# A change to a kernel

A Trainium2 kernel in raw Bass. Each change is traced through the code before it is run; then its result is given, and at the end why.

## The inputs

From the reference program:

~~~python
kernel_name = 'mk_conv_preact_d4_conv_nhwc128_e787d1'
~~~

The reference program's inputs, by name, type and shape:

~~~text
x: float32 [2, 128, 128, 128]
L0_conv_Wq: float32 [128, 128]
L0_conv_bq: float32 [128]
L0_conv_Wk: float32 [128, 128]
L0_conv_bk: float32 [128]
L0_conv_Wv: float32 [128, 128]
L0_conv_bv: float32 [128]
L0_conv_Wp: float32 [128, 128]
L0_conv_bp: float32 [128]
L0_conv_bias_table: float32 [2209, 4]
L1_conv_w1: float32 [128, 128, 16, 2]
L1_conv_w2: float32 [128, 128, 16, 2]
L1_conv_ff_w0: float32 [128, 512]
L1_conv_ff_b0: float32 [512]
L1_conv_ff_w1: float32 [512, 128]
L1_conv_ff_b1: float32 [128]
L1_conv_ln_g: float32 [128]
L1_conv_ln_b: float32 [128]
L2_conv_Wf: float32 [128, 128]
L2_conv_bf: float32 [128]
L2_conv_Wi: float32 [128, 128]
L2_conv_bi: float32 [128]
L2_conv_Wd: float32 [128, 128]
L2_conv_bd: float32 [128]
L2_conv_A_real: float32 [64, 7, 7]
L2_conv_A_imag: float32 [64, 7, 7]
L2_conv_B_real: float32 [64, 7, 7]
L2_conv_B_imag: float32 [64, 7, 7]
L3_conv_W_in: float32 [512, 128]
L3_conv_conv_w: float32 [256, 1, 3, 3]
L3_conv_conv_b: float32 [256]
L3_conv_x_proj_w: float32 [4, 40, 256]
L3_conv_dt_proj_w: float32 [4, 256, 8]
L3_conv_dt_proj_b: float32 [4, 256]
L3_conv_A_logs: float32 [1024, 16]
L3_conv_Ds: float32 [1024]
L3_conv_ln_w: float32 [256]
L3_conv_ln_b: float32 [256]
L3_conv_W_out: float32 [128, 256]
~~~

## The kernel

This version passes the check below. Parts that the changes do not touch are left out, as marked.

~~~python
from contextlib import ExitStack
import numpy as np
import concourse.bass as bass
from concourse import mybir
F32 = mybir.dt.float32
FR = mybir.dt.float32r
BF16 = mybir.dt.bfloat16
ALU = mybir.AluOpType
ACT = mybir.ActivationFunctionType
B, HW, C = 2, 128, 128
L = HW * HW
EPS = 1e-5
class Eng:
    def __init__(self, eng):
        self.eng, self.past = eng, {}
    def wait_ge(self, sem, n):
        if n > self.past.get(sem.name, 0):
            self.eng.wait_ge(sem, n)
            self.past[sem.name] = n
# ... lines 20 to 25 left out
    def sems(self, n):
        return [self.sem() for _ in range(n)]
    def buf(self, name, *shape, dt=F32, parts=128):
        n = int(np.prod(shape))
        t = self.ctx.enter_context(self.nc.sbuf_tensor(f"{self.name}_{name}", [parts, n], dt))
        a = t[:, :]
        if len(shape) == 2:
            a = a.rearrange("p (a b) -> p a b", a=shape[0])
        elif len(shape) == 3:
            a = a.rearrange("p (a b c) -> p a b c", a=shape[0], b=shape[1])
        elif len(shape) == 4:
            a = a.rearrange("p (a b c d) -> p a b c d", a=shape[0], b=shape[1], c=shape[2])
        return a
    def bufs(self, k, name, *shape, dt=F32, parts=128):
        return [self.buf(f"{name}{i}", *shape, dt=dt, parts=parts) for i in range(k)]
# ... lines 41 to 44 left out
        def _(e):
            e.sem_clear(range(nums[0], nums[-1] + 1))
# ... lines 47 to 79 left out
        nc.vector.scalar_tensor_tensor(out=d["nb"], in0=sm[:, 0:2], scalar=-1.0, in1=d["rs"],
                                       op0=ALU.mult, op1=ALU.mult).then_inc(s, 1)
def first_stats(nc, pool, ps, d, I):
    with ExitStack() as ctx:
        ph = Phase(nc, pool, ctx, "st")
# ... lines 85 to 90 left out
            def _(e):
                sp = Eng(e)
                for n in range(8):
                    sp.wait_ge(done, n - 3)
                    e.dma_start(x[n % 4], I["x"][:, n // 4, (n % 4) * 4096:(n % 4 + 1) * 4096]).then_inc(xs[n % 4], 16)
                    if n == 3:
                        for c in ("grp", "ident", "avg"):
                            e.dma_start(d[c], I[c]).then_inc(consts, 16)
            @block.vector
            def _(e):
                v = Eng(e)
                for n in range(8):
                    v.wait_ge(xs[n % 4], 16 * (n // 4 + 1))
                    b, q = n // 4, n % 4
                    for j in range(8):
                        at = (q * 8 + j) * 6
                        t = nc.vector.bn_stats(d["stats"][:, b, at:at + 6], x[q][:, j * 512:(j + 1) * 512])
                    t.then_inc(done, 1)
                v.wait_ge(done, 8)
                norm.aggregate(v, d["stats"])
                norm.on_dve(v)
            @block.tensor
            def _(e):
                pe = Eng(e)
                pe.wait_ge(consts, 48)
                norm.on_pe(pe)
            @block.scalar
            def _(e):
                norm.on_act(Eng(e))
    clear(nc, pool)
NO = 8
def l0_order():
    order = []
# ... lines 124 to 170 left out
    order = l0_order()
    sl_no, sl_end, ends = {}, [], {"a": 0, "v": 0}
    for kind, x in order:
        if kind in ("k", "v", "q", "s0", "s1"):
# ... lines 175 to 183 left out
        ph = Phase(nc, pool, ctx, "l0")
        w3, wp, rel, bv4 = ph.buf("w3", 3, 128), ph.buf("wp", 128), ph.buf("rel", 2, 4, 1024), ph.buf("bv4", 6)
        raw = ph.bufs(NO, "raw", 8, 72)
# ... lines 187 to 193 left out
        slot = [ps[:, 2 * i:2 * i + 2, :] for i in range(2)]
        PTp, Ob = [ps[:, 4 + i, :] for i in range(2)], [ps[:, 6 + i, :] for i in range(2)]
        w_ld, rel_ld, w_ok, b_mm, b_ok = ph.sems(5)
        x_ld, out_st = ph.sems(NO), ph.sems(2)
        x_nrm, sl_mm, sl_act, sl_dve, nm_done, e_done, pt_mm, pt_a, pt_d = ph.sems(9)
# ... lines 199 to 202 left out
            def _(e):
                sp = Eng(e)
                for j, n in enumerate("qkv"):
                    e.dma_start(w3[:, j, :], I["w" + n]).then_inc(w_ld, 16)
                e.dma_start(wp, I["wp"]).then_inc(w_ld, 16)
                e.dma_start(bv4[:, 0:4], I["b0"]).then_inc(w_ld, 16)
                for kind, x in order:
                    if kind == "load":
                        b, hf, o = x // 36, x // 18 % 2, x % 18
                        r0 = 1 if o == 0 else 119 if o == 17 else 8 * o - 8
                        if x >= NO:
                            sp.wait_ge(x_nrm, x - NO + 1)
                            sp.wait_ge(res, 4 * last_row(x - NO) + 4)
                        src = xin[:, b, :].rearrange("p (r c) -> p r c", c=128)
                        e.dma_start(raw[x % NO], src[:, r0:r0 + 8, 56 * hf:56 * hf + 72]).then_inc(x_ld[x % NO], 16)
                        if x == 3:
                            e.dma_start(rel, I["rel"].rearrange("p (a b c) -> p a b c", a=2, b=4)).then_inc(rel_ld, 16)
                    elif kind == "res" and x % 4 == 3:
                        row = x // 4
                        b, hf, wi = row // 16, row // 8 % 2, row % 8
                        sp.wait_ge(res, x + 1)
                        dst = xout[:, b, :].rearrange("p (r c) -> p r c", c=128)
                        e.dma_start(dst[:, wi * 16:wi * 16 + 16, 64 * hf:64 * hf + 64],
                                    outb[row % 2]).then_inc(out_st[row % 2], 16)
                for i in range(2):
                    sp.wait_ge(out_st[i], 16 * 16)
# ... lines 229 to 247 left out
                            t = nc.gpsimd.tensor_scalar(dst, sr, d["rs"][:, b:b + 1], d["nb"][:, b:b + 1], ALU.mult, ALU.add)
# ... lines 249 to 316 left out
                                t = nc.tensor.transpose(PTp[g4][:, g * 128:(g + 1) * 128], Pb[x % 4][:, c:c + 128], d["ident"])
# ... lines 318 to 442 left out
    order, mp_no = [], {}
# ... lines 444 to 450 left out
def layer1(nc, pool, ps, d, I, xin, xout):
    steps, mp_no = l1_steps()
    mp = lambda f, N: 64 * (N // 32) + mp_no[f, N % 32] + 1
    with ExitStack() as ctx:
        ph = Phase(nc, pool, ctx, "l1")
# ... lines 456 to 466 left out
        bank = [ps[:, i, :] for i in range(8)]
        c_ld, w_ld, ff_ld = ph.sems(3)
        x_ld, xr_ld, out_st = ph.sems(4), ph.sems(4), ph.sems(3)
        xa, xv, xt_mm, x_cp, d_mm, f_ev, g_mm, ga, gd, gp_mm, gt_cp, i_mm, i_ev = ph.sems(13)
        h1_mm, h1a, h1v, h2_mm, h2_ev, mp_mm, mp_fr, sq_done, sd_done, y_dv, add, st = ph.sems(12)
        norm = Norm(nc, ph, d, ps)
        with nc.Block() as block:
# ... lines 474 to 506 left out
            def _(e):
                pl = Eng(e)
                for N in range(64):
                    pl.wait_ge(y_dv, 3 * N + 3)
                    pl.wait_ge(xr_ld[N % 4], 16 * (N // 4 + 1))
                    pl.wait_ge(st, N - 2)
                    pl.wait_ge(out_st[N % 3], 16 * (N // 3))
                    nc.gpsimd.tensor_tensor(outr[N % 3], yr[N % 2], xr[N % 4], ALU.add).then_inc(add, 1)
            @block.tensor
            def _(e):
# ... lines 517 to 538 left out
                for b in range(B):
                    for dr in range(2):
                        idx = 2 * b + dr
                        for g in range(32):
                            G = 32 * idx + g
                            need = 4 * b + (4 if dr else g // 8 + 1)
# ... lines 545 to 610 left out
            def _(e):
                act = Eng(e)
                for b in range(B):
                    for q in range(4):
                        act.wait_ge(x_ld[q], 16 * (b + 1))
                        part = xf[:, q * 4096:q * 4096 + 2048]
                        nc.scalar.activation(part, part, ACT.Identity, bias=d["nb"][:, b:b + 1],
                                             scale=d["rs"][:, b:b + 1]).then_inc(xa, 1)
# ... lines 619 to 637 left out
                    for f, n in steps:
                        N = 32 * b + n
                        if f == "f1":
                            for m in range(3):
                                act.wait_ge(h1_mm, 4 * N + m + 1)
                                act.wait_ge(h2_mm, N - 1)
                                nc.scalar.activation(h1r[N % 2][:, m, :], bank[(4 * n + m) % 3], ACT.Relu,
                                                     bias=sm[:, m:m + 1]).then_inc(h1a, 1)
                        elif f == "f2":
# ... lines 647 to 649 left out
                            nc.scalar.activation(h2r[N % 2], bank[3 + n % 2], ACT.Identity,
                                                 bias=sm[:, 4:5]).then_inc(h2_ev, 1)
# ... lines 652 to 667 left out
                        nc.vector.tensor_scalar(part, part, d["rs"][:, b:b + 1], d["nb"][:, b:b + 1], ALU.mult,
                                                ALU.add).then_inc(xv, 1)
# ... lines 670 to 733 left out
def layer2(nc, pool, ps, d, I, xin, xout):
    N = 512
    NC = L // N
    at = lambda names, n, name: len(names) * n + names.index(name) + 1
    A_, E_, P_, V_ = ((lambda n, name, t=t: at(t, n, name)) for t in (L2_ACT, L2_PE, L2_POOL, L2_DVE))
    with ExitStack() as ctx:
        ph = Phase(nc, pool, ctx, "l2")
# ... lines 741 to 749 left out
        bank = [ps[:, i, :] for i in range(8)]
        c_ld, k_cp, pk_mm, pk_cp, act_s, pe_s, dve_s, pool_s, mv_a, mv_mm = ph.sems(10)
        bas_ld, xc_ld, xp_ld, res_ld, out_st = (ph.sems(2) for _ in range(5))
# ... lines 753 to 756 left out
        with nc.Block() as block:
            @block.sync
            def _(e):
                sp = Eng(e)
                def load(n):
                    s, i, sl = sets[n % 2], n % 2, slice(n * N, (n + 1) * N)
                    if n >= 2:
                        sp.wait_ge(dve_s, V_(n - 2, "st1"))
                        sp.wait_ge(pool_s, P_(n - 2, "o"))
                        sp.wait_ge(act_s, A_(n - 2, "xp1"))
                        sp.wait_ge(pe_s, E_(n - 2, "e1"))
                    e.dma_start(s["bas"], I["basis"][:, sl]).then_inc(bas_ld[i], 16)
                    e.dma_start(s["xc"], xin[:, :, sl]).then_inc(xc_ld[i], 16)
                    for o, x in halves(s["xp"], xin, n):
                        e.dma_start(o, x).then_inc(xp_ld[i], 16)
                    for o, x in halves(s["res"], xin, n):
                        e.dma_start(o, x).then_inc(res_ld[i], 16)
                e.dma_start(WG.rearrange("p a b -> p (a b)"), I["wg"]).then_inc(c_ld, 16)
                e.dma_start(bg, I["bg"]).then_inc(c_ld, 16)
                e.dma_start(kern.rearrange("p a b -> p (a b)"), I["kern"]).then_inc(c_ld, 16)
                load(0)
                for n in range(NC):
                    if n + 1 < NC:
                        load(n + 1)
                    sp.wait_ge(pool_s, P_(n, "o"))
                    for o, x in halves(outs[n % 2], xout, n):
                        e.dma_start(x, o).then_inc(out_st[n % 2], 16)
                for i in range(2):
                    sp.wait_ge(out_st[i], 64 * NC // 2)
            @block.tensor
            def _(e):
                pe = Eng(e)
                pe.wait_ge(c_ld, 48)
# ... lines 790 to 797 left out
                for n in range(NC):
                    s, i = sets[n % 2], n % 2
                    pe.wait_ge(bas_ld[i], 16 * (n // 2 + 1))
                    for j, w in enumerate((kern[:, 0, :], nk[:, 0, :], kern[:, 1, :], nk[:, 1, :])):
# ... lines 802 to 804 left out
                        nc.tensor.matmul(bank[j], w, s["bas"], start=True, stop=True).then_inc(pe_s, 1)
# ... lines 806 to 827 left out
            def _(e):
                act = Eng(e)
                for n in range(NC):
# ... lines 831 to 835 left out
                    for b in range(B):
                        nc.scalar.activation(s["xc"][:, b, :], s["xc"][:, b, :], ACT.Identity, bias=d["nb"][:, b:b + 1],
                                             scale=d["rs"][:, b:b + 1]).then_inc(act_s, 1)
                    for j, nm in enumerate(("Ar", "Ai")):
                        act.wait_ge(pe_s, E_(n, nm))
                        nc.scalar.activation(s["q2"][:, j, :], bank[j], ACT.Square).then_inc(act_s, 1)
# ... lines 842 to 844 left out
                    for k, gn in enumerate(("f0", "f1", "g0", "g1")):
                        act.wait_ge(pe_s, E_(n, gn))
                        nc.scalar.activation(s[gn[0]][:, k % 2, :], bank[4 + (6 * n + k) % 4], ACT.Sigmoid,
                                             bias=bg[:, k:k + 1]).then_inc(act_s, 1)
                    for h in range(2):
                        act.wait_ge(pe_s, E_(n, ("e0", "e1")[h]))
                        nc.scalar.activation(s["e"][:, h, :], bank[4 + (6 * n + 4 + h) % 4], ACT.Abs,
                                             bias=bg[:, 4 + h:5 + h]).then_inc(act_s, 1)
# ... lines 853 to 855 left out
                    nc.scalar.activation(s["e"], s["e"], ACT.Exp, scale=-1.0).then_inc(act_s, 1)
                    act.wait_ge(act_s, A_(n, "ex"))
                    nc.scalar.activation(s["e"], s["e"], ACT.Ln, bias=1.0).then_inc(act_s, 1)
                    act.wait_ge(xp_ld[i], 64 * (n // 2 + 1))
                    act.wait_ge(pk_cp, 1)
                    for h in range(2):
                        nc.scalar.activation(s["xp"][:, h, :], s["xp"][:, h, :], ACT.Identity, bias=pk[:, 2 * h + 1:2 * h + 2],
                                             scale=pk[:, 2 * h:2 * h + 1]).then_inc(act_s, 1)
                norm.on_act(act)
            @block.gpsimd
            def _(e):
# ... lines 867 to 871 left out
                for n in range(NC):
# ... lines 873 to 899 left out
                    pl.wait_ge(dve_s, V_(n, "r1"))
# ... lines 901 to 905 left out
            def _(e):
# ... lines 907 to 921 left out
                v.wait_ge(c_ld, 48)
                nc.vector.tensor_copy(nk[0:64, :, :], kern[0:64, 2:4, :])
                nc.vector.tensor_scalar(nk[64:128, :, :], kern[64:128, 2:4, :], -1.0, None, ALU.mult).then_inc(k_cp, 1)
                v.wait_ge(pk_mm, 1)
                nc.vector.tensor_copy(pk, bank[0][:, 0:4]).then_inc(pk_cp, 1)
                nc.vector.tensor_scalar(bg[:, 0:2], bg[:, 0:2], 2.0, None, ALU.add).then_inc(k_cp, 1)
                M, A, S = ALU.mult, ALU.add, ALU.subtract
                for n in range(NC):
# ... lines 930 to 941 left out
                    nc.vector.reciprocal(s["u2"], s["u1"]).then_inc(dve_s, 1)
# ... lines 943 to 974 left out
                    tt(s["m2"], s["m2"], A, s["u2"])
                    tt(s["u3"], s["u1"], M, s["tau"])
                    tt(s["a2"], s["u4"], M, s["u4"])
                    tt(s["a2"], s["a2"], A, s["u4"])
                    ts(s["u2"], s["u5"], -1.0, 1.0, M, A)
                    tt(s["a2"], s["a2"], A, s["u2"])
                    tt(s["b2"], s["u4"], M, s["u5"])
                    tt(s["b2"], s["u2"], S, s["b2"])
                    tt(s["u1"], s["a2"], M, s["u3"])
                    tt(s["u2"], s["a2"], M, s["m2"])
                    tt(s["u2"], s["b2"], S, s["u2"])
                    tt(s["u3"], s["a1"], M, s["u1"])
                    tt(s["u4"], s["u3"], M, s["tau"])
                    tt(s["u5"], s["a1"], M, s["u2"])
                    tt(s["m2"], s["b1"], M, s["u1"])
                    tt(s["u4"], s["u4"], A, s["u5"])
                    tt(s["u4"], s["u4"], A, s["m2"])
                    tt(s["b2"], s["b1"], M, s["u2"])
                    tt(s["u3"], s["u3"], M, s["del"])
                    tt(s["b2"], s["b2"], S, s["u3"])
                    v.wait_ge(pool_s, P_(n, "Mv"))
                    tt(s["w2"], s["w2"], M, s["u4"].unsqueeze(1).broadcast_to([128, 2, N]))
                    v.wait_ge(pool_s, P_(n, "o"))
                    for h in range(2):
                        mine()
                        nc.vector.bn_stats(d["stats"][:, h, n * 6:n * 6 + 6], outs[i][:, h, :]).then_inc(dve_s, 1)
                v.wait_ge(dve_s, V_(NC - 1, "st1"))
                for h in range(2):
                    nc.vector.bn_aggr(mvp[:, h, :], d["stats"][:, h, :]).then_inc(mv_a, 1)
                v.wait_ge(mv_mm, 1)
                for b in range(B):
# ... lines 1006 to 1121 stand in the diff
CHUNKS = [(b, kk, c, n == 0) for b in range(B) for kk in range(4)
          for n, c in enumerate(range(NCH) if kk < 2 else range(NCH - 1, -1, -1))]
NU = 32 * len(CHUNKS)
AHEAD = 9
def on_vector(it, g):
    m = it % 32
    return m in (15, 16) or g == 1 and m % 2 == 1 and m not in (5, 9, 13)
def scan_order():
    prep = {6: "x0", 7: "x1", 9: "ct", 11: "d0", 12: "d1", 13: "d2", 14: "d3", 17: "sp"}
    NC = len(CHUNKS)
    turn = {20: "t0", 21: "t1"}
    order = [("fetch", 0)]
    for k in prep.values():
        order += [(k, 0), (k + "_", 0)]
        if k == "x1":
# ... lines 1137 to 1139 left out
    for s in range(NU + 24):
        n, m = divmod(s, 32)
# ... lines 1142 to 1157 left out
        for at, kind in turn.items():
# ... lines 1159 to 1171 left out
        for at, kind in ((11, "yd0"), (13, "yd1")):
# ... lines 1173 to 1177 left out
        for at, kind in ((17, "yl"), (20, "t0_"), (21, "t1_"), (23, "yst")):
# ... lines 1179 to 1189 left out
def scan(nc, pool, ps, d, I):
    U, Y, BD = d["U"], d["Y"], d["BD"]
    order = scan_order()
# ... lines 1193 to 1195 left out
    for kind, x in order:
        if kind in ("x0", "x1", "ct", "d0", "d1", "d2", "d3", "t0", "t1"):
# ... lines 1198 to 1221 left out
        b, kk, c, _ = CHUNKS[j // 2]
        t = c * TL + part(j) * SL
        return Y[kk % 2, b, t:t + SL, :].rearrange("(j p) d -> p j d", p=128)
    with ExitStack() as ctx:
        ph = Phase(nc, pool, ctx, "sc")
# ... lines 1227 to 1237 left out
        a_exp, a_ok, b_st, sp_done, du_done, e0_done, fo_done = ph.sems(7)
        par_ld, u_ld, y_ld, y_st = ph.sems(2), ph.sems(2), ph.sems(2), ph.sems(2)
        b_ld = ph.sems(NBB)
        ex_done, db_done, sc_done, st_done, fw_mm, ev_a, ev_v, bk_mm = ph.sems(8)
        xb_mm, xb_act, xb_dve, ye_a, ye_v = ph.sems(5)
        with nc.Block() as block:
            @block.sync
            def _(e):
                sp = Eng(e)
                for kind, x in order:
                    if kind == "fetch":
                        b, kk, c, first = CHUNKS[x]
                        if first:
                            q = pno(x)
                            xp, dtw, pc, A, dg = par[q % 2]
# ... lines 1253 to 1269 left out
                    elif kind == "bb":
                        sp.wait_ge(b_st, 32 * (x // 16 + 1))
                        sp.wait_ge(db_done, x - NBB + 1)
                        src = BD[x // 8].rearrange("n t -> (n t)")[x % 8 * 2 * SL:(x % 8 + 1) * 2 * SL]
                        e.dma_start(Bb[x % NBB].rearrange("p a b -> p (a b)"),
                                    src.partition_broadcast(128)).then_inc(b_ld[x % NBB], 16)
# ... lines 1276 to 1287 left out
            def _(e):
                pe = Eng(e)
                def take(kind, x):
                    no = xb_no[kind, x]
# ... lines 1292 to 1360 left out
            def _(e):
                act = Eng(e)
                def exp(x, h):
# ... lines 1364 to 1369 left out
                    nc.scalar.activation(dA[q % 3], de[n % 2][:, h, s0 * SL:(s0 + 1) * SL], ACT.Exp,
                                         scale=par[pno(n) % 2][3][:, h, m:m + 1]).then_inc(ex_done, 1)
                for kind, x in order:
                    if kind == "fetch":
                        if CHUNKS[x][3]:
                            q = pno(x)
                            xp, dtw, pc, A, dg = par[q % 2]
# ... lines 1377 to 1386 left out
                    elif kind in ("x0_", "x1_"):
# ... lines 1388 to 1390 left out
                        nc.scalar.copy(X[:, q * SL:(q + 1) * SL], xb[0:48, :]).then_inc(xb_act, 1)
# ... lines 1392 to 1402 left out
                    elif kind == "sp_":
# ... lines 1404 to 1407 left out
                        for h in range(2):
                            nc.scalar.activation(de[x % 2][:, h, :], tmp[:, h, :], ACT.Softplus,
                                                 bias=par[pno(x) % 2][2][:, h, 16:17]).then_inc(sp_done, 1)
                    elif kind == "e0":
                        act.wait_ge(sp_done, 2 * x + 2)
                        act.wait_ge(a_ok, pno(x) + 1)
                        for j in (2 * x, 2 * x + 1):
                            act.wait_ge(st_done, 8 * (j - 4))
                            at = part(j) * SL + first_col(j)
                            for h in range(2):
                                t = nc.scalar.activation(E0[j % 4][:, h, :], par[pno(x) % 2][3][:, h, :], ACT.Exp,
                                                         scale=de[x % 2][:, h, at:at + 1])
# ... lines 1420 to 1447 left out
            def _(e):
                pl = Eng(e)
                for kind, x in order:
# ... lines 1451 to 1455 left out
                    elif kind == "dbu":
                        j, m = x // 8, 2 * (x % 8)
                        n = j // 2
                        if x >= 3:
                            jj, mm = (x - 3) // 8, 2 * ((x - 3) % 8)
# ... lines 1461 to 1465 left out
                            nc.gpsimd.tensor_tensor(state[:, mm:mm + 2, :], hr[(x - 3) % 3][:, :, :, end],
                                                    E0[ne % 4].rearrange("p h m -> p m h")[:, mm:mm + 2, :],
                                                    ALU.mult).then_inc(st_done, 1)
# ... lines 1469 to 1471 left out
                        nc.gpsimd.tensor_tensor(dBu[x % 3],
                                                du[n % 2][:, :, s0 * SL:(s0 + 1) * SL].unsqueeze(1).broadcast_to([128, 2, 2, SL]),
                                                Bb[x % NBB].unsqueeze(2).broadcast_to([128, 2, 2, SL]),
                                                ALU.mult).then_inc(db_done, 1)
                        if not starts(j):
                            pl.wait_ge(st_done, x - 7)
                            pl.wait_ge(db_done, x + 1)
                            at = dBu[x % 3][:, :, :, first_col(j)]
                            nc.gpsimd.tensor_tensor(at, at, state[:, m:m + 2, :], ALU.add).then_inc(fo_done, 1)
            @block.vector
            def _(e):
                v = Eng(e)
                for kind, x in order:
# ... lines 1485 to 1489 left out
                    elif kind == "scan":
# ... lines 1491 to 1497 left out
                        for h in range(2):
                            v.wait_ge(ex_done, 2 * x + h + 1)
                            nc.vector.tensor_tensor_scan(
                                hr[P % 3][:, x % 2, h, ::step], dA[(2 * x + h) % 3][:, ::step],
                                dBu[P % 3][:, x % 2, h, ::step], 0.0, ALU.mult, ALU.add).then_inc(sc_done, 1)
                    elif kind == "evv":
                        j, m = divmod(x, 16)
                        for g in range(2):
                            if on_vector(x, g):
# ... lines 1507 to 1509 left out
                                at = 4 * part(j) + 2 * g
                                c = CT[j // 2 % 2][:, at:at + 2, 8 + m:9 + m].broadcast_to([128, 2, 256])
                                nc.vector.tensor_tensor(hs[x % 3][:, 2 * g:2 * g + 2, :], hT[g], c,
                                                        ALU.mult).then_inc(ev_v, 1)
# ... lines 1514 to 1518 left out
                    elif kind in ("t0_", "t1_") and kk_of(x) >= 2:
# ... lines 1520 to 1523 left out
                        nc.vector.tensor_tensor(yt, xb, yt, ALU.add).then_inc(xb_dve, 1)
    clear(nc, pool)
def gate(nc, pool, ps, d, I, xin, xout):
    Y, N, NU = d["Y"], 512, 64
    order = [(k, s - lag) for s in range(NU + 4) for lag, k in ((4, "g4"), (3, "g3"), (2, "g2"), (1, "g1"), (0, "g0"))
             if 0 <= s - lag < NU]
    with ExitStack() as ctx:
        ph = Phase(nc, pool, ctx, "gt")
# ... lines 1532 to 1536 left out
        c_ld, y_add, xn_s, zp_mm, z_ev, gs, sq, nrm, tp_mm, tp_ev, zg, op_mm, o_dv = ph.sems(13)
        x_ld, y_ld, y2_ld, out_st = ph.sems(6), ph.sems(5), ph.sems(4), ph.sems(3)
        with nc.Block() as block:
            @block.sync
            def _(e):
                sp = Eng(e)
                e.dma_start(wz, I["winz"]).then_inc(c_ld, 16)
                e.dma_start(wo.rearrange("p a b -> p (a b)"), I["wout"]).then_inc(c_ld, 16)
                e.dma_start(lnp.rearrange("p a b -> p (a b)"), I["lnp"]).then_inc(c_ld, 16)
                for kind, n in order:
                    b, r = n // 32, n % 32
                    if kind == "g0":
                        sp.wait_ge(o_dv, n - 5)
                        e.dma_start(xr[n % 6], xin[:, b, r * N:(r + 1) * N]).then_inc(x_ld[n % 6], 16)
                        sp.wait_ge(tp_mm, 2 * (n - 4))
                        e.dma_start(yr[n % 5], Y[0, b, r * N:(r + 1) * N, :].rearrange("(a p) d -> p a d", p=128)
                                    ).then_inc(y_ld[n % 5], 16)
                        sp.wait_ge(y_add, n - 3)
                        e.dma_start(y2r[n % 4], Y[1, b].rearrange("(w h) d -> w h d", h=128)[:, 4 * r:4 * r + 4, :]
                                    ).then_inc(y2_ld[n % 4], 16)
                    elif kind == "g4":
                        sp.wait_ge(o_dv, n + 1)
                        e.dma_start(xout[:, b, r * N:(r + 1) * N], outr[n % 3]).then_inc(out_st[n % 3], 16)
                for i in range(3):
                    sp.wait_ge(out_st[i], 16 * ((NU + 2 - i) // 3))
            @block.gpsimd
            def _(e):
                pl = Eng(e)
                for kind, n in order:
                    if kind == "g3":
                        pl.wait_ge(tp_ev, 2 * n + 2)
                        pl.wait_ge(z_ev, 2 * n + 2)
                        nc.gpsimd.tensor_tensor(zr[n % 5], zr[n % 5], gr[n % 3], ALU.mult).then_inc(zg, 1)
                    elif kind == "g1":
                        pl.wait_ge(y_ld[n % 5], 16 * (n // 5 + 1))
                        pl.wait_ge(y2_ld[n % 4], 16 * (n // 4 + 1))
                        nc.gpsimd.tensor_tensor(yr[n % 5], yr[n % 5], y2r[n % 4], ALU.add).then_inc(y_add, 1)
            @block.tensor
            def _(e):
                pe = Eng(e)
                pe.wait_ge(c_ld, 48)
                for kind, n in order:
                    if kind == "g4":
                        pe.wait_ge(zg, n + 1)
                        pe.wait_ge(o_dv, n - 1)
                        for h in range(2):
                            t = nc.tensor.matmul(op[n % 2], wo[:, h, :], zr[n % 5][:, h, :], start=(h == 0), stop=(h == 1))
                        t.then_inc(op_mm, 1)
                    elif kind == "g3":
                        pe.wait_ge(nrm, n + 1)
                        for h in range(2):
                            k = 2 * n + h
                            pe.wait_ge(tp_ev, k - 3)
                            for a in range(4):
                                t = nc.tensor.transpose(tp[k % 4][:, a * 128:(a + 1) * 128],
                                                        yr[n % 5][:, a, h * 128:(h + 1) * 128], d["ident"])
                            t.then_inc(tp_mm, 1)
                    elif kind == "g1":
                        pe.wait_ge(xn_s, n + 1)
                        for h in range(2):
                            k = 2 * n + h
                            pe.wait_ge(z_ev, k - 1)
                            nc.tensor.matmul(zp[k % 2], wz[:, h * 128:(h + 1) * 128], xnr[n % 2], start=True,
                                             stop=True).then_inc(zp_mm, 1)
            @block.scalar
            def _(e):
                act = Eng(e)
                act.wait_ge(c_ld, 48)
                for kind, n in order:
                    if kind == "g3":
                        act.wait_ge(zg, n - 2)
                        for h in range(2):
                            k = 2 * n + h
                            act.wait_ge(tp_mm, k + 1)
                            nc.scalar.activation(gr[n % 3][:, h, :], tp[k % 4], ACT.Identity, bias=lnp[:, h, 1:2],
                                                 scale=lnp[:, h, 0:1]).then_inc(tp_ev, 1)
                    elif kind == "g2":
                        act.wait_ge(gs, 4 * n + 3)
                        nc.scalar.activation(sdr[n % 3], sdr[n % 3], ACT.Sqrt).then_inc(sq, 1)
                    elif kind == "g1":
                        act.wait_ge(op_mm, n - 4)
                        for h in range(2):
                            k = 2 * n + h
                            act.wait_ge(zp_mm, k + 1)
                            nc.scalar.activation(zr[n % 5][:, h, :], zp[k % 2], ACT.Silu).then_inc(z_ev, 1)
            @block.vector
            def _(e):
                v = Eng(e)
                for kind, n in order:
                    if kind == "g4":
                        v.wait_ge(op_mm, n + 1)
                        v.wait_ge(out_st[n % 3], 16 * (n // 3))
                        nc.vector.tensor_tensor(outr[n % 3], xr[n % 6], op[n % 2], ALU.add).then_inc(o_dv, 1)
# ... lines 1630 to 1636 left out
                    elif kind == "g2":
# ... lines 1638 to 1648 left out
                        nc.vector.tensor_scalar(sd, mv[:, :, 1], EPS, None, ALU.add).then_inc(gs, 1)
                        v.wait_ge(sq, n + 1)
                        nc.vector.reciprocal(sd, sd).then_inc(gs, 1)
                    elif kind == "g1":
                        b = n // 32
                        v.wait_ge(x_ld[n % 6], 16 * (n // 6 + 1))
                        v.wait_ge(zp_mm, 2 * (n - 1))
                        nc.vector.tensor_scalar(xnr[n % 2], xr[n % 6], d["rs"][:, b:b + 1], d["nb"][:, b:b + 1],
                                                ALU.mult, ALU.add).then_inc(xn_s, 1)
    clear(nc, pool)
def program(nc, I, xin, scratch, out):
    with ExitStack() as ctx:
        d = {}
        mem = ctx.enter_context(nc.sbuf_tensor("base", [128, 800], F32))
        ps = ctx.enter_context(nc.psum_tensor("ps", [128, 8, 512], F32))
        at = 0
# ... lines 1665 to 1673 left out
        d["BD"] = nc.dram_tensor("BD", (2 * len(CHUNKS), 16, SL), F32).ap()
# ... lines 1675 to 1682 left out
def _rel_index():
    q = np.arange(256)
    o, cb, r, c = np.meshgrid(np.arange(4), np.arange(2), np.arange(8), np.arange(16), indexing="ij")
# ... lines 1686 to 1688 left out
def _lay(inputs):
    g = {n: np.asarray(a) for n, a in inputs.items()}
    f = np.float32
    I = {"x": np.ascontiguousarray(g["x"].transpose(3, 0, 1, 2).reshape(128, B, L))}
# ... lines 1693 to 1699 left out
    I["ident"] = np.eye(128, dtype=f)
    I["avg"] = np.full((128, 128), 1 / 128, f)
    I["wf"] = np.ascontiguousarray(np.stack([g[f"L1_conv_w{n}"].transpose(0, 2, 3, 1) for n in (1, 2)])
                                   .reshape(2, 128, 4096))
# ... lines 1704 to 1706 left out
    I["dft"] = (np.stack([np.sin(th), np.cos(th), -np.sin(th)], 2).reshape(128, 48) * n_).astype(f)
    w = np.where(m == 0, 1.0, 2.0) * n_
    I["idft"] = np.stack([w * np.cos(th), -w * np.sin(th)], 2).reshape(128, 32).T.astype(f)
    I["ff0"] = g["L1_conv_ff_w0"]
    I["ff1"] = g["L1_conv_ff_w1"].reshape(4, 128, 128).transpose(1, 0, 2).reshape(128, 512)
    I["b1"] = np.concatenate([g["L1_conv_ff_b0"].reshape(4, 128).T] +
                             [g["L1_conv_" + n][:, None] for n in ("ff_b1", "ln_g", "ln_b")], 1)
    I["wg"] = np.concatenate([g[f"L2_conv_W{n}"] for n in "fid"], 1)
    bg = [g[f"L2_conv_b{n}"][64 * h:64 * h + 64] for n in "fid" for h in range(2)]
    I["bg"] = np.stack([np.concatenate([v, v]) for v in bg], 1)
    kern = np.zeros((128, 4, 2, 64), f)
    for i, n in enumerate("AB"):
        re, im = (g[f"L2_conv_{n}_{p}"].reshape(64, 49).T[:, None, :] for p in ("real", "imag"))
        kern[0:49, i], kern[64:113, i] = re, im
        kern[0:49, 2 + i], kern[64:113, 2 + i] = im, re
    I["kern"] = kern.reshape(128, 512)
    p, q = np.arange(49) // 7, np.arange(49) % 7
    u = np.arange(128)
    ph = (u[None, :, None] * (60 + p)[:, None, None] + u[None, None, :] * (60 + q)[:, None, None]) % 128
    ph = (2 * np.pi * ph / 128).reshape(49, L)
    basis = np.zeros((128, L), f)
    basis[0:49], basis[64:113] = np.cos(ph), np.sin(ph)
# ... lines 1729 to 1735 stand in the diff
    pw = g["L3_conv_x_proj_w"].transpose(0, 2, 1)
    xp[:, :, 0:8], xp[:, :, 8:24], xp[:, :, 32:48] = pw[:, :, 0:8], pw[:, :, 24:40], pw[:, :, 8:24]
    I["xproj"] = xp.reshape(4, 2, 128, 48).transpose(0, 2, 1, 3).reshape(4, 128, 96)
    I["dtw"] = g["L3_conv_dt_proj_w"].transpose(0, 2, 1)
    par = np.concatenate([g["L3_conv_A_logs"].reshape(4, 256, 16), g["L3_conv_dt_proj_b"].reshape(4, 256, 1),
                          g["L3_conv_Ds"].reshape(4, 256, 1)], 2)
    I["par"] = par.reshape(4, 2, 128, 18).transpose(0, 2, 1, 3).reshape(4, 128, 36)
    I["lnp"] = np.stack([half(g["L3_conv_ln_w"]), half(g["L3_conv_ln_b"])], 2).transpose(1, 0, 2).reshape(128, 4)
    I["wout"] = g["L3_conv_W_out"].T.reshape(2, 128, 128).transpose(1, 0, 2).reshape(128, 256)
    return I
def _build(nc, arrays):
    I = {n[3:]: nc.dram_tensor(n, a.shape, mybir.dt.from_np(a.dtype), kind="ExternalInput").ap()
         for n, a in arrays.items()}
    out = nc.dram_tensor("out_dram", (128, B, L), F32, kind="ExternalOutput").ap()
    scratch = [nc.dram_tensor(f"scr{i}", (128, B, L), F32).ap() for i in range(2)]
    program(nc, I, I["x"], scratch, out)
def kernel(**inputs):
    import concourse.bacc as _bacc
    from concourse.bass_utils import run_bass_kernel_spmd as _run
    arrays = {f"in_{n}": np.ascontiguousarray(a) for n, a in _lay(inputs).items()}
# ... lines 1756 to 1758 left out
    return np.ascontiguousarray(r.results[0]["out_dram"].reshape(128, B, HW, HW).transpose(1, 2, 3, 0))
~~~

## The check

Each version is built for the chip and then run in the instruction-level simulator with its race detector on. The run must end, and the outputs must be finite and agree with the reference within bounds. A version can fail by a data race, a semaphore race, a deadlock, NaN or inf, wrong values, a read of memory that it has not written, or a refusal by the build. The simulator fills memory that was never written with NaN and refuses most reads of bytes that still belong to an earlier tile.

## Change 1, to the kernel above

~~~diff
--- before.py
+++ after.py
@@ -1006,116 +1006,178 @@
                     nc.vector.tensor_copy(d["mv"][:, b, :], bank[4][:, 2 * b:2 * b + 2]).then_inc(norm.dve, 1)
                 norm.on_dve(v)
     clear(nc, pool)
+PE_TAPS, DVE_TAPS = (0, 4, 8), (1, 2, 3, 5, 6, 7)
+def conv_order():
+    order = []
+    rows = lambda n: 33 if n % 4 in (0, 3) else 34
+    tasks = lambda n: [("in", n, h, q) for q in range((rows(n) + 3) // 4) for h in range(2)]
+    order += tasks(0)
+    for u in range(33):
+        if u < 32:
+            order += [("tap", u // 4, h, 2 * u + h) for h in range(2)]
+            if u < 28:
+                t = tasks(u // 4 + 1)
+                order += t[u % 4 * 5:u % 4 * 5 + 5]
+        if u:
+            order += [("silu", (u - 1) // 4, h, 2 * u - 2 + h) for h in range(2)]
+    return order
 def conv(nc, pool, ps, d, I, xin):
     U = d["U"]
+    order = conv_order()
+    in_no = {}
+    for kind, *x in order:
+        if kind == "in":
+            in_no[tuple(x)] = len(in_no)
+    rows = lambda g: (max(32 * g - 1, 0), min(32 * g + 33, 128))
+    off = lambda n: 1 if n % 4 == 0 else 0
+    num = lambda n: 33 if n % 4 in (0, 3) else 34
+    wiped = {3: 1, 4: 2, 7: 3}
+    NT = len(PE_TAPS)
     with ExitStack() as ctx:
         ph = Phase(nc, pool, ctx, "cv")
-        win, cwb, cb = ph.buf("win", 256), ph.buf("cwb", 9, 256), ph.buf("cb", 2)
-        strips, raws = ph.bufs(2, "strip", 34, 130), ph.bufs(2, "raw", 34, 128)
+        win, wb, cb, cw = ph.buf("win", 256), ph.buf("wb", 2, 256), ph.buf("cb", 2), ph.buf("cw", 2, 9)
+        dg, pb = ph.buf("dg", NT, 2, 128), ph.buf("pb", 2, 2)
+        raws = ph.bufs(2, "raw", 34, 128)
+        xc = [ph.bufs(2, f"xc{i}", 34, 130) for i in range(2)]
+        acc = ph.bufs(4, "acc", 8, 128)
         u1, u2 = ph.bufs(2, "u1", 4, 32, 32), ph.bufs(2, "u2", 4, 32, 32)
-        c_ld, cw_done, zero, x_nrm, mm, ev, cpv, cpp = ph.sems(8)
+        slot = [ps[:, 2 * i:2 * i + 2, :] for i in range(3)]
+        bank = [ps[:, 6 + i, :] for i in range(2)]
+        c_ld, w_ok, b_mm, b_ok, zero, in_mm, xc_ev, tp_mm, dv, su = ph.sems(10)
         x_ld, u1_st, u2_st = ph.sems(2), ph.sems(2), ph.sems(2)
-        order = [(b, g) for b in range(B) for g in range(4)]
-        rows = lambda g: (max(32 * g - 1, 0), min(32 * g + 33, 128))
-        zeros = lambda n: 2 + sum(1 for q in range(2, n + 1) if q % 4 in (0, 3))
+        last_in = lambda n: max(v for key, v in in_no.items() if key[0] == n)
         with nc.Block() as block:
             @block.sync
             def _(e):
                 sp = Eng(e)
                 def load(n):
-                    b, g = order[n]
+                    b, g = divmod(n, 4)
                     r0, r1 = rows(g)
-                    o = r0 - (32 * g - 1)
-                    sp.wait_ge(x_nrm, n - 1)
-                    e.dma_start(raws[n % 2][:, o:o + r1 - r0, :].rearrange("p a b -> p (a b)"),
+                    if n >= 2:
+                        sp.wait_ge(in_mm, last_in(n - 2) + 1)
+                    e.dma_start(raws[n % 2][:, 0:r1 - r0, :].rearrange("p a b -> p (a b)"),
                                 xin[:, b, r0 * 128:r1 * 128]).then_inc(x_ld[n % 2], 16)
                 e.dma_start(win, I["winx"]).then_inc(c_ld, 16)
                 e.dma_start(cb, I["convb"]).then_inc(c_ld, 16)
-                e.dma_start(cwb.rearrange("p a b -> p (a b)"), I["convw"].partition_broadcast(128)).then_inc(c_ld, 16)
+                e.dma_start(cw.rearrange("p a b -> p (a b)"), I["convwt"]).then_inc(c_ld, 16)
                 load(0)
-                for n, (b, g) in enumerate(order):
-                    if n + 1 < len(order):
-                        load(n + 1)
+                load(1)
+                for n in range(8):
+                    b, g = divmod(n, 4)
+                    if n + 2 < 8:
+                        load(n + 2)
                     for h in range(2):
-                        m = 2 * n + h
-                        sp.wait_ge(ev, 8 * m + 8)
+                        sp.wait_ge(su, 2 * (8 * n + 6 + h) + 2)
                         e.dma_start(U[0, b, h, :, g * 4096:(g + 1) * 4096],
-                                    u1[m % 2].rearrange("p a r c -> p (a r c)")).then_inc(u1_st[m % 2], 16)
-                        sp.wait_ge(cpv, m + 1)
-                        sp.wait_ge(cpp, m + 1)
+                                    u1[h].rearrange("p a r c -> p (a r c)")).then_inc(u1_st[h], 16)
                         e.dma_start(U[1, b, h].rearrange("p (a q l) -> p a q l", a=4, q=4)[:, :, g, :],
-                                    u2[m % 2].rearrange("p a r c -> p a (r c)")).then_inc(u2_st[m % 2], 16)
+                                    u2[h].rearrange("p a r c -> p a (r c)")).then_inc(u2_st[h], 16)
                 for i in range(2):
                     sp.wait_ge(u1_st[i], 128)
                     sp.wait_ge(u2_st[i], 128)
             @block.tensor
             def _(e):
                 pe = Eng(e)
-                pe.wait_ge(cw_done, 9)
-                for n in range(8):
-                    pe.wait_ge(x_nrm, n + 1)
+                pe.wait_ge(c_ld, 48)
+                for h in range(2):
+                    t = nc.tensor.matmul(bank[0][:, 2 * h:2 * h + 2], win[:, h * 128:(h + 1) * 128], d["nb"],
+                                         start=True, stop=True)
+                t.then_inc(b_mm, 1)
+                pe.wait_ge(w_ok, 1)
+                pe.wait_ge(b_ok, 1)
+                for kind, n, h, x in order:
+                    if kind == "in":
+                        no = in_no[n, h, x]
+                        r0, r1 = 4 * x, min(4 * x + 4, num(n))
+                        pe.wait_ge(x_ld[n % 2], 16 * (n // 2 + 1))
+                        pe.wait_ge(xc_ev, no - 1)
+                        nc.tensor.matmul(bank[no % 2][:, 0:128 * (r1 - r0)], wb[:, n // 4, h * 128:(h + 1) * 128],
+                                         raws[n % 2][:, r0:r1, :].rearrange("p a b -> p (a b)"),
+                                         start=True, stop=True).then_inc(in_mm, 1)
+                    elif kind == "tap":
+                        r = 8 * (x // 2 % 4)
+                        need = min(r + 9 - off(n), num(n) - 1) // 4
+                        pe.wait_ge(xc_ev, in_no[n, h, need] + 1)
+                        pe.wait_ge(zero, 1 + sum(1 for q in wiped if q <= n))
+                        if x >= 3:
+                            u, hh = divmod(x - 3, 2)
+                            pe.wait_ge(dv, 12 * u + hh + 1)
+                        for j in range(2):
+                            for i, tap in enumerate(PE_TAPS):
+                                at, dx = r + 4 * j + tap // 3, tap % 3
+                                t = nc.tensor.matmul(slot[x % 3][:, j, :].rearrange("p (r c) -> p r c", r=4), dg[:, i, h, :],
+                                                     xc[n % 2][h][:, at:at + 4, dx:dx + 128],
+                                                     start=(i == 0), stop=(i == NT - 1))
+                        t.then_inc(tp_mm, 1)
+            @block.scalar
+            def _(e):
+                act = Eng(e)
+                act.wait_ge(b_mm, 1)
+                nc.scalar.copy(pb.rearrange("p a b -> p (a b)"), bank[0][:, 0:4]).then_inc(b_ok, 1)
+                act.wait_ge(b_ok, 1)
+                for kind, n, h, x in order:
+                    if kind == "in":
+                        no = in_no[n, h, x]
+                        r0, r1 = 4 * x, min(4 * x + 4, num(n))
+                        act.wait_ge(in_mm, no + 1)
+                        if n >= 2:
+                            act.wait_ge(tp_mm, 8 * (n - 1))
+                            act.wait_ge(dv, 48 * (n - 1))
+                        nc.scalar.activation(xc[n % 2][h][:, off(n) + r0:off(n) + r1, 1:129],
+                                             bank[no % 2][:, 0:128 * (r1 - r0)].rearrange("p (a b) -> p a b", b=128),
+                                             ACT.Identity, bias=pb[:, h, n // 4:n // 4 + 1]).then_inc(xc_ev, 1)
+                    elif kind == "silu":
+                        u = x // 2
+                        r = 8 * (u % 4)
+                        act.wait_ge(dv, 12 * u + 10 + h + 1)
+                        act.wait_ge(u1_st[h], 16 * n)
+                        act.wait_ge(u2_st[h], 16 * n)
+                        src = acc[x % 4].rearrange("p r (a c) -> p a r c", a=4)
+                        nc.scalar.activation(u1[h][:, :, r:r + 8, :], src, ACT.Silu, bias=cb[:, h:h + 1]).then_inc(su, 1)
+                        nc.scalar.activation(u2[h][:, :, :, r:r + 8].rearrange("p a c r -> p a r c"), src, ACT.Silu,
+                                             bias=cb[:, h:h + 1]).then_inc(su, 1)
+            @block.gpsimd
+            def _(e):
+                pl = Eng(e)
+                for i in range(2):
                     for h in range(2):
-                        for r4 in range(8):
-                            k = 16 * n + 8 * h + r4
-                            pe.wait_ge(ev, k - 7)
-                            for tap in range(9):
-                                dy, dx = tap // 3, tap % 3
-                                t = nc.tensor.matmul(ps[:, k % 8, :].rearrange("p (r c) -> p r c", r=4),
-                                                     cwb[:, tap, h * 128:(h + 1) * 128],
-                                                     strips[n % 2][:, 4 * r4 + dy:4 * r4 + dy + 4, dx:dx + 128],
-                                                     start=(tap == 0), stop=(tap == 8))
-                            t.then_inc(mm, 1)
-            @block.scalar
-            def _(e):
-                act = Eng(e)
-                for n, (b, g) in enumerate(order):
-                    r0, r1 = rows(g)
-                    o, nr = r0 - (32 * g - 1), r1 - r0
-                    act.wait_ge(x_ld[n % 2], 16 * (n // 2 + 1))
-                    act.wait_ge(mm, 16 * (n - 1))
-                    act.wait_ge(zero, zeros(n))
-                    nc.scalar.activation(strips[n % 2][:, o:o + nr, 1:129], raws[n % 2][:, o:o + nr, :], ACT.Identity,
-                                         bias=d["nb"][:, b:b + 1], scale=d["rs"][:, b:b + 1]).then_inc(x_nrm, 1)
+                        nc.gpsimd.memset(xc[i][h][:, :, 0:1], 0.0)
+                        t = nc.gpsimd.memset(xc[i][h][:, :, 129:130], 0.0)
+                        if i == 0:
+                            t = nc.gpsimd.memset(xc[i][h][:, 0, 1:129], 0.0)
+                t.then_inc(zero, 1)
+                for n in wiped:
+                    pl.wait_ge(tp_mm, 8 * (n - 1))
+                    pl.wait_ge(dv, 48 * (n - 1))
                     for h in range(2):
-                        m = 2 * n + h
-                        act.wait_ge(cpv, m - 1)
-                        act.wait_ge(cpp, m - 1)
-                        act.wait_ge(u1_st[m % 2], 16 * (m // 2))
-                        act.wait_ge(c_ld, 48)
-                        for r4 in range(8):
-                            k = 8 * m + r4
-                            act.wait_ge(mm, k + 1)
-                            nc.scalar.activation(u1[m % 2][:, :, 4 * r4:4 * r4 + 4, :],
-                                                 ps[:, k % 8, :].rearrange("p (r a c) -> p a r c", r=4, a=4), ACT.Silu,
-                                                 bias=cb[:, h:h + 1]).then_inc(ev, 1)
-            @block.gpsimd
-            def _(e):
-                pl = Eng(e)
-                for m in range(16):
-                    pl.wait_ge(ev, 8 * m + 8)
-                    pl.wait_ge(u2_st[m % 2], 16 * (m // 2))
-                    for a in (0, 2):
-                        t = nc.gpsimd.tensor_copy(u2[m % 2][:, a, :, :], u1[m % 2][:, a, :, :].rearrange("p r c -> p c r"))
-                    t.then_inc(cpp, 1)
+                        t = nc.gpsimd.memset(xc[n % 2][h][:, 0 if n % 4 == 0 else 33, 1:129], 0.0)
+                    t.then_inc(zero, 1)
             @block.vector
             def _(e):
                 v = Eng(e)
                 v.wait_ge(c_ld, 48)
-                for tap in range(9):
-                    nc.vector.tensor_tensor(cwb[:, tap, :], cwb[:, tap, :], win, ALU.mult).then_inc(cw_done, 1)
-                for s in strips:
-                    nc.vector.memset(s, 0.0).then_inc(zero, 1)
-                for n, (b, g) in enumerate(order):
-                    if g in (0, 3) and n > 1:
-                        v.wait_ge(mm, 16 * (n - 1))
-                        nc.vector.memset(strips[n % 2][:, 0 if g == 0 else 33, :], 0.0).then_inc(zero, 1)
+                for i, tap in enumerate(PE_TAPS):
                     for h in range(2):
-                        m = 2 * n + h
-                        v.wait_ge(ev, 8 * m + 8)
-                        v.wait_ge(u2_st[m % 2], 16 * (m // 2))
-                        for a in (1, 3):
-                            t = nc.vector.tensor_copy(u2[m % 2][:, a, :, :], u1[m % 2][:, a, :, :].rearrange("p r c -> p c r"))
-                        t.then_inc(cpv, 1)
+                        nc.vector.tensor_scalar(dg[:, i, h, :], d["ident"], cw[:, h, tap:tap + 1], None, ALU.mult)
+                for b in range(2):
+                    t = nc.vector.tensor_scalar(wb[:, b, :], win, d["rs"][:, b:b + 1], None, ALU.mult)
+                t.then_inc(w_ok, 1)
+                for u in range(32):
+                    n, r = u // 4, 8 * (u % 4)
+                    v.wait_ge(zero, 1 + sum(1 for q in wiped if q <= n))
+                    for i, tap in enumerate(DVE_TAPS):
+                        for h in range(2):
+                            k = 2 * u + h
+                            if i:
+                                v.wait_ge(dv, 12 * u + 2 * (i - 1) + h + 1)
+                            else:
+                                v.wait_ge(tp_mm, k + 1)
+                                v.wait_ge(su, 2 * (k - 4) + 2)
+                            at, dx = r + tap // 3, tap % 3
+                            nc.vector.scalar_tensor_tensor(
+                                out=acc[k % 4], in0=xc[n % 2][h][:, at:at + 8, dx:dx + 128], scalar=cw[:, h, tap:tap + 1],
+                                in1=acc[k % 4] if i else slot[k % 3].rearrange("p j (r c) -> p (j r) c", c=128),
+                                op0=ALU.mult, op1=ALU.add).then_inc(dv, 1)
     clear(nc, pool)
 TL, SL = 1024, 512
 NCH = L // TL
@@ -1729,7 +1791,7 @@
     I["basis"] = basis
     win = g["L3_conv_W_in"].T
     I["winx"], I["winz"] = win[:, 0:256], win[:, 256:512]
-    I["convw"] = g["L3_conv_conv_w"].reshape(256, 9).T.reshape(2304)
+    I["convwt"] = g["L3_conv_conv_w"].reshape(2, 128, 9).transpose(1, 0, 2).reshape(128, 18)
     half = lambda v: v.reshape(2, 128, *v.shape[1:])
     I["convb"] = half(g["L3_conv_conv_b"]).T
     xp = np.zeros((4, 256, 48), f)
~~~

### Trace

1. Hunks.
 - `conv_order`: new issue order of "in", "tap" and "silu" tasks.
 - SBUF buffers: `wb`, `cw`, `dg`, `pb`, four `xc`, four `acc`. `strips` and `cwb` go.
 - PSUM: `slot` is banks 0-5 in pairs, `bank` is banks 6-7.
 - Semaphores: 10 plus 6.
 - Sync: loads wait on `in_mm`, stores on `su`.
 - Tensor: in-projection into `bank`, three diagonal taps into `slot`.
 - Scalar: evicts to `xc`, writes `u1` and `u2` by Silu.
 - GpSimd: border memsets.
 - Vector: builds `dg` and `wb`, runs six taps.
 - `_lay`: `convwt` replaces `convw`.

2. Is the algebra the same? Formerly `rs*x+nb`, zero padded, met `cwb = conv weight * win`. Now `wb = win*rs` per input channel, and `pb[h,b] = win.T @ nb`. `bank[0][:, 2*h:2*h+2]` lays pb out as h*2+b, which matches `pb[:, h, n // 4:...]`. The padding is zero after the projection, as the old zero strips gave. `dg` holds the identity times `cw[:, h, tap]`, so its matmul scales each output channel. Taps (0,4,8) and (1,2,3,5,6,7) cover nine once. `convwt` reshaped (2,128,9) and transposed gives partition, h, tap: 18 columns, matching `cw`. Values agree.

3. Startup. Three DMAs give `c_ld` 48, and tensor and vector wait for 48. Scalar reads `cb` only after `b_mm`, which tensor issued after that wait. The second pb matmul restarts bank 6, but clears bits, not data, as the Trainium skill's PSUM page states, and no group accumulates there. Tensor waits `b_ok` before "in" 0 reuses bank 6. `w_ok` sits on the last of eight vector instructions, and the vector queue is strict FIFO. Every constant has its writer first.

4. "in" indices. Rows are 33 or 34, giving 9 chunks per h and 18 tasks; slices of 5,5,5,3 over four u place them all before the taps of the next n. For `no`, `pe.wait_ge(xc_ev, no - 1)` means evictions through no-2 are done, the last user of `bank[no % 2]`. For n=0 the data go to rows 1..33 (off 1); for n=1, rows 0..33; for n=3, rows 0..32. The last chunk has 1 or 2 rows and the rearrange with b=128 fits. Loads write raws rows 0..num-1, exactly those read. `load(2)` waits in_mm 18, all readers of n=0. No slot problem here.

5. Are halo rows ready at a tap? For u=0, n=0: strip rows 0..9, need = min(0+9-1, 32)//4 = 2, chunk rows 8..11, covering data row 8. For n=1, u=7: r=24, need = min(33,33)//4 = 8. For n=7: min(33,32)//4 = 8. `xc_ev` counts in scalar order, so earlier chunks are done too. Vector reads the same rows after `tp_mm >= k+1`, which comes after those waits.

6. Border zeros. Columns 0 and 129 are cleared once and never rewritten, since evicts use 1:129. Row 0 of buffer 0 is cleared for n=0, overwritten by n=2, and wiped for n=4. Row 33 of buffer 1 is written by n=1, wiped for n=3, rewritten by n=5, wiped for n=7. Waits for n=3 are tp_mm 16 and dv 96: n=0 and n=1 entirely done. For n=4: 24 and 144; for n=7: 48 and 288. Readers wait `1 + sum(...)`: 2 at n=3, 3 at n=4, 4 at n=7. Then n=5 overwrites row 33 only after tp_mm 32, which followed zero 2. Only the last memset increments `zero`; each Q7 core takes its queue in order, so its completion covers the earlier ones.

7. Scalar no longer waits on `zero` before its first evicts, so could they collide with the column memsets? Evicts write columns 1:129 and, for n=0, rows 1..33; the memsets write columns 0 and 129 and row 0. The bytes are disjoint, though interleaved at a 130-element pitch. Only a checker working on covering ranges would object; byte-wise there is no conflict. This stays a small residual risk.

8. Reuse of `xc`. For n>=2, scalar waits tp_mm 8(n-1) and dv 48(n-1). There are 8 tap increments and 48 vector increments per n, so all readers of n-2 are done.

9. Slots. Tap x waits for x-3: with x=3, u=0, hh=0, dv>=1, the i=0, h=0 read of slot 0. With x=6: divmod(3,2)=(1,1), dv>=14, equal to 12+1+1. Only i=0 reads PSUM, so the bank pair is free then. Other concurrent traffic is in other banks, so no bank collision arises. Each j is its own bank with its own start/stop group of 512 columns. The vector operand merges j and r contiguously into 8x128 and is the instruction's only PSUM input.

10. `acc`. The i=0 write waits `su >= 2*(k-4)+2`, both Silus of k-4. Each later tap waits dv 12u+2(i-1)+h+1, precisely the previous write of that acc: u=0, i=1, h=0 gives 1. The Trainium skill's VectorE page says the DRAIN after every DVE op does not make a same-engine read-after-write safe; this wait orders it. Silu waits 12u+11+h, the i=5 increment. The chain is complete.

11. Stores. Silu x=8n+6+h is the last writer of u1[h] and u2[h]; sync waits `su` 2x+2. The next n writes only after u1_st[h] and u2_st[h] reach 16n, so each has one store in flight. Eight stores give 128. The u2 output view is a, r, c with strides 1024, 1, 32, so it stores column-major as the old copies did; three free dims fit the operand's 4-D layout.

12. Deadlock? At u, tensor taps need vector's i=0 of x-3 and scalar's evicts. For n=1 at u=0 scalar waits only in_mm. At u=4 evicts for n=2 wait dv 48, vector through u=3; vector u=3 needs silu of u=1, issued by scalar at iteration 2. Silu at u=5 (x=8) needs stores of n=0, which need silu x=6,7, issued at u=4; sync's preceding `load(2)` needs in_mm 18, long met. At the last trips, u=32 issues silu 62,63 with dv 384 = 32*12. GpSimd's wipe for n=7 needs n<=5 work only, while evicts for n=7 do not wait on it. No cycle appears.

13. Space. Floats: 256+512+2+18+768+4+8704+17680+4096+16384 = 48424, or 193,696 bytes; with `base` 3,200 it is 196,896. The usable trn2 partition is about 208 KiB (212,992), so it fits with some 15 KiB left, unless unseen allocations take it. Sixteen semaphores are fewer than the 28 `layer1` draws.

14. No fault was found. The riskiest new access is scalar's eviction into `xc` without a wait on `zero`; `[..., 1:129]` against columns 0 and 129 keeps the bytes apart, and `pe.wait_ge(zero, ...)` with the vector's twin closes the reads. The forecast is a pass, with a range-based race report or a space refusal as the lesser possibilities.

Verdict before the run: it passes the check (chance of passing: 84 in 100).

### Result

The version passed the check. It also gave the right result on a Trainium2 chip.

## Why change 1 passed

A near version deadlocked:

~~~text
DeadlockException: Deadlock detected!
simulate(): machine quiescent with 5 timeline(s) still parked — deadlock:
  Core 0: PE is stuck at I-56311 (EventSemaphore, just before kernel.py:1093): s10 (Sem110) is 16 and must be >= 32. PL I-239042 (TensorTensor, kernel.py:1630) would add 1, but comes 10470 instructions after I-57441, where PL is stuck; 194 more instructions would add to it.
  Core 0: ACT is stuck at I-57012 (EventSemaphore, just before kernel.py:1125): s5 (Sem105) is 36 and must be >= 37. PE I-56312 (Matmult, kernel.py:1093) would add 1, but comes 1 instruction after I-56311, where PE is stuck; 619 more instructions would add to it.
[cut]
~~~

From that version to this one:

~~~diff
--- before.py
+++ after.py
@@ -1062,8 +1062,9 @@
                 e.dma_start(cw.rearrange("p a b -> p (a b)"), I["convwt"]).then_inc(c_ld, 16)
                 load(0)
+                load(1)
                 for n in range(8):
                     b, g = divmod(n, 4)
-                    if n + 1 < 8:
-                        load(n + 1)
+                    if n + 2 < 8:
+                        load(n + 2)
                     for h in range(2):
                         sp.wait_ge(su, 2 * (8 * n + 6 + h) + 2)
~~~

The near version breaks in sync's queue. `load(n)` for n of 2 or more shares one in-order stream with the stores, which wait `sp.wait_ge(su, 2 * (8 * n + 6 + h) + 2)`.

`conv_order` at u=4 issues taps 8 and 9, then the first five "in" tasks of n=2, then silu 6 and 7. Scalar therefore reaches silu 6 only after evicting n=2 chunks, and these need raw rows from `load(2)`.

In the near version `load(2)` came at loop trip n=1, behind the n=0 stores, whose first wait is su 14. Sync waited for silu 6, scalar for `in_mm`, tensor for the load. The message fits: PE has s10 at 16 and needs 32, likely `x_ld[0]` for n=2. ACT has s5 at 36 and needs 37, likely `in_mm` for the first n=2 chunk, after 18 + 18. Sync's own line is cut, and the named PL adder is likely a later phase's reuse of the semaphore.

Here `load(1)` precedes the loop and `load(n + 2)` the stores of n. `load(2)` waits only in_mm 18, so the cycle is gone. Generally it needs 18(n+1) chunks, issued by u=4n-1 for n≥1, while the stores of n wait for silus issued at u=4n+4. The message shows the rule: the `Matmult` that ACT needs "comes 1 instruction after I-56311, where PE is stuck", so a queue's later instruction does not pass its wait.

The trace in hindsight. Step 12 decided it: it put silu 6 and 7 at u=4 and noted that "sync's preceding load(2) needs in_mm 18, long met", the link that the near version lacks.

Two steps hold a false number. Step 12: "silu 62,63 with dv 384"; silu 62 waits 372+10+0+1 = 383, only 63 waits 384. Step 13: "fewer than the 28 `layer1` draws"; the printed lines draw 3+11+13+12 = 39.

The result settles the two doubts left: no range-based race report on the `xc` border, and no space refusal. Step 13's total counted only the printed allocations; the left-out lines could have held more.

To carry over. When loads and stores share one in-order queue, place each prefetch in that queue and check that no store wait ahead of it needs an instruction that another engine issues only after consuming the prefetched data.
